# A change to a kernel

A Trainium2 kernel in raw Bass. Each change is traced through the code before it is run; then its result is given, and at the end why.

## The inputs

From the reference program:

~~~python
kernel_name = 'mk_perceiver_d2_seqx_r4_be23e5'
~~~

The reference program's inputs, by name, type and shape:

~~~text
x: float32 [32, 32, 256]
ctx_1024: float32 [32, 257, 256]
L0_xattn_w_q: float32 [256, 256]
L0_xattn_w_k: float32 [256, 256]
L0_xattn_w_v: float32 [256, 256]
L0_xattn_w_o: float32 [256, 256]
L0_xattn_b_o: float32 [256]
L0_attn_norm_w: float32 [256]
L0_attn_W_in: float32 [1024, 256]
L0_attn_conv_w: float32 [512, 1, 4]
L0_attn_conv_b: float32 [512]
L0_attn_W_x: float32 [192, 512]
L0_attn_W_dt: float32 [512, 64]
L0_attn_b_dt: float32 [512]
L0_attn_A_log: float32 [512, 64]
L0_attn_Dp: float32 [512]
L0_attn_W_out: float32 [256, 512]
L0_ffn_g1: float32 [256]
L0_ffn_g2: float32 [256]
L0_ffn_Wq: float32 [256, 256]
L0_ffn_Wkc: float32 [64, 256]
L0_ffn_Wvc: float32 [64, 256]
L0_ffn_Wo: float32 [256, 256]
L0_ffn_Wr: float32 [8, 256]
L0_ffn_expert_bias: float32 [8]
L0_ffn_sW1: float32 [256, 256]
L0_ffn_sW2: float32 [256, 256]
L0_ffn_sW3: float32 [256, 256]
L0_ffn_eW1: float32 [8, 256, 256]
L0_ffn_eW2: float32 [8, 256, 256]
L0_ffn_eW3: float32 [8, 256, 256]
L1_attn_Wq: float32 [256, 256]
L1_attn_Wk: float32 [256, 256]
L1_attn_Wv: float32 [256, 256]
L1_attn_conv_q: float32 [256, 4]
L1_attn_conv_k: float32 [256, 4]
L1_attn_conv_v: float32 [256, 4]
L1_attn_W_init: float32 [1, 16, 16, 16]
L1_attn_ln_gamma: float32 [16]
L1_attn_ln_beta: float32 [16]
L1_attn_Wg: float32 [256, 256]
L1_attn_Wo: float32 [256, 256]
L1_ffn_gate_w: float32 [256, 8]
L1_ffn_gate_b: float32 [8]
L1_ffn_w1: float32 [8, 256, 512]
L1_ffn_b1: float32 [8, 512]
L1_ffn_w2: float32 [8, 512, 256]
L1_ffn_b2: float32 [8, 256]
~~~

## The kernel

This version passes the check below. Parts that the changes do not touch are left out, as marked.

~~~python
from contextlib import ExitStack
import concourse.bass as bass
import numpy as np
from concourse import mybir
ALU = mybir.AluOpType
ACT = mybir.ActivationFunctionType
AX = mybir.AxisListType
F32 = mybir.dt.float32
BF16 = mybir.dt.bfloat16
U32 = mybir.dt.uint32
P = 128
B = 32
L = 32
T = B * L
D = 256
DC = D // P
HALF = 512
NH = T // HALF
TT = T // P
SK = 257
XH = 16
DK = D // XH
# ... lines 23 to 29 left out
BIG = 1e30
# ... lines 31 to 75 left out
    def at(self, name, n):
        return self[name], self.base.get(name, (name, 0))[1] + n
class Chain:
    def __init__(self, eng, sem):
        self.eng, self.sem, self.n = eng, sem, 0
    def link(self, ins):
        self.n += 1
        ins.then_inc(self.sem, 1)
        self.eng.wait_ge(self.sem, self.n)
    def step(self, ins):
        self.n += 1
        ins.then_inc(self.sem, 1)
    def sync(self):
        self.eng.wait_ge(self.sem, self.n)
def build(nc, A, out, first=0, last=5):
    ctx = ExitStack()
    with ctx:
        S = Sems(nc, ctx, first)
        ar = ctx.enter_context(nc.sbuf_tensor("arena", [P, 51 * 1024], F32))
        ps = ctx.enter_context(nc.psum_tensor("ps", [P, 8, HALF], F32))
        dist = nc.dram_tensor("dist", (3, T, 87), F32, kind="Internal").ap()
        def view(off, *shape):
            n = int(np.prod(shape))
            v = ar[:, off:off + n]
            if len(shape) == 1:
                return v
            names = "abcd"[:len(shape)]
            return v.rearrange(f"p ({' '.join(names)}) -> p {' '.join(names)}", **dict(zip(names, shape)))
        def bview(off, *shape):
            n = int(np.prod(shape))
            v = ar[:, off:off + (n + 1) // 2].bitcast(BF16)
            if len(shape) == 1:
                return v
            names = "abcd"[:len(shape)]
            return v.rearrange(f"p ({' '.join(names)}) -> p {' '.join(names)}", **dict(zip(names, shape)))
        K = 1024
        xT = view(0, DC, T)
        CONST = 44 * K
        EXTRA = 46 * K + 64
# ... lines 115 to 119 left out
        identb = bview(CONST + 428, P)
# ... lines 121 to 166 left out
        def norm_act(act, name, src, sq, eps_n, rms=False):
# ... lines 168 to 174 left out
            for h in range(NH):
                act.wait_ge(*S.at(f"{name}_var", h + 1))
                nc.scalar.activation(n_sd[:, 4 * h:4 * h + 4], ps[:, h, 4 * h:4 * h + 4], ACT.Sqrt,
                                     bias=eps[:, eps_n:eps_n + 1]).then_inc(S[f"{name}_sd"], 1)
        def norm_dve(ch, name, src, xc, dst, rms=False, gain=None):
            dve = ch.eng
            if not rms:
                for h in range(NH):
                    dve.wait_ge(*S.at(f"{name}_mean", h + 1))
                    sl = slice(h * HALF, (h + 1) * HALF)
                    nc.vector.tensor_tensor(xc[:, :, sl], src[:, :, sl],
                                            ps[:, h:h + 1, :].broadcast_to([P, DC, HALF]),
                                            ALU.subtract).then_inc(S[f"{name}_xc"], 1)
# ... lines 188 to 191 left out
            for h in range(NH):
                dve.wait_ge(*S.at(f"{name}_bc", h + 1))
                sl = slice(h * HALF, (h + 1) * HALF)
# ... lines 195 to 204 left out
        x0 = dict(
            wq=view(20 * K, DC, D), wk=view(20 * K + 512, DC, D), wv=view(21 * K, DC, D), wo=view(21 * K + 512, DC, D),
            bo=view(22 * K, DC),
            slope=bview(22 * K + 16, 4, P), pos=bview(22 * K + 16 + 256, SK + 1),
# ... lines 209 to 213 left out
            v=[view(27 * K + 512 * j, 2, D) for j in range(2)],
            plast=view(12 * K, 4, B), pick=view(12 * K + 128, 2, P), own=view(12 * K + 384, L),
# ... lines 216 to 227 left out
        def x_loads(sp):
            load(sp, "ld_x", (x0["wq"], A["L0_xattn_w_q"]), (x0["wk"], A["L0_xattn_w_k"]),
                 (x0["wv"], A["L0_xattn_w_v"]), (x0["wo"], A["L0_xattn_w_o"]), (x0["bo"], A["L0_xattn_b_o"]), (x0["cl"], A["ctx_lastT"]),
                 *((x0["slope32"][r:r + 6], A["c_slope"]) for r in (0, 64)), *((x0["pos32"][r:r + 6], A["c_pos"]) for r in (0, 64)),
                 (x0["pick"], A["c_pick"]), (x0["own"], A["c_own"]), shared="loads")
# ... lines 233 to 240 left out
        def x_pe(pe):
# ... lines 242 to 253 left out
            def proj(b, j, i):
# ... lines 255 to 264 left out
                for t in range(2):
                    for k in range(DC):
                        mm = nc.tensor.matmul(ps[:, 6, t * D:(t + 1) * D], cx[:, k, t * P:(t + 1) * P],
                                              x0["wv"][:, k, :], start=(k == 0), stop=(k == 1))
                mm.then_inc(S["x_v"], 1)
            def scores(b, j):
# ... lines 271 to 274 left out
                for c in range(DC):
                    for k in range(2):
                        g, r = 2 * c + k, slice(64 * k, 64 * k + 64)
                        nc.tensor.matmul(ps[:, g, 0:SK], x0["qb"][j][r, g * P:(g + 1) * P], x0["kT"][j][r, c, :],
                                         start=True, stop=False)
                    for k in range(2):
                        g, r = 2 * c + k, slice(64 * k, 64 * k + 6)
# ... lines 282 to 329 left out
        def x_act(act):
            act.wait_ge(*S.at("ld_const", dma_n["ld_const"]))
            norm_act(act, "xn", Xn, Xo, 0)
            def keys(b, j):
                act.wait_ge(*S.at("x_k", b + 1))
                nc.scalar.copy(x0["kT"][j], ps[:, 4:6, 0:SK]).then_inc(S["x_kev"], 1)
            def exps(b, j):
                act.wait_ge(*S.at("x_max", b + 1))
                for g in range(4):
                    nc.scalar.activation(x0["p"][j][:, g, :], ps[:, g, 0:SK], ACT.Exp,
                                         bias=x0["st"][j][:, 0, g:g + 1],
                                         accum_out=x0["st"][j][:, 1, g:g + 1]).then_inc(S["x_exp"], 1)
            def turned(b):
                act.wait_ge(*S.at("x_pt", 2 * b + 1))
                act.wait_ge(*S.at("x_or", b + 1))
                nc.scalar.copy(x0["pT"][:, 0, :], ps[:, 4, :]).then_inc(S["x_pt0ev"], 1)
# ... lines 346 to 359 left out
        def x_dve(ch):
# ... lines 361 to 370 left out
            ch.link(nc.vector.tensor_reduce(x0["par"], hmask.rearrange("p (a i) -> p i a", i=2), AX.X, ALU.add))
            nc.vector.tensor_copy(x0["vl"].rearrange("p c b -> p (c b)"), ps[:, 0, 0:DC * B]).then_inc(S["x_vlast"], 1)
            for r in (slice(0, 6), slice(64, 70)):
# ... lines 374 to 416 left out
            for g in range(4):
                nc.vector.tensor_tensor(x0["spread"][:, g], x0["plast"][:, g, :].unsqueeze(2).broadcast_to([P, B, L]),
                                        x0["own"].unsqueeze(1).broadcast_to([P, B, L]), ALU.mult).then_inc(S["x_spread"], 1)
            outs(B - 1)
            dve.wait_ge(*S.at("x_vlast", 1))
            for g in range(4):
                c, h = g // 2, g % 2
                dve.wait_ge(*S.at("x_last", g + 1))
                ch.link(nc.vector.tensor_tensor(
# ... lines 426 to 430 left out
            for g in range(4):
                m, h = g // 2, g % 2
                dve.wait_ge(*S.at("xw_mm", g + 1))
                ch.link(nc.vector.scalar_tensor_tensor(out=half(xT, m, h), in0=ps[:, g, :], scalar=x0["bo"][:, m:m + 1],
# ... lines 435 to 475 left out
        m_wout = view(SM, IC, D)
# ... lines 477 to 479 left out
        m_diag = view(EXTRA, IC, KW, P)
# ... lines 481 to 484 left out
        TAIL = EXTRA + 2048
# ... lines 486 to 506 left out
        def m_load(sp):
# ... lines 508 to 513 left out
            with nc.allow_non_contiguous_dma(reason="the bias as one row"):
# ... lines 515 to 580 left out
        def m_pe(pe):
# ... lines 582 to 647 left out
            def spread(n, weights, g, t, u):
# ... lines 649 to 651 left out
                for jj in range(2):
                    r = slice(32 * (2 * u + jj), 32 * (2 * u + jj) + 32)
# ... lines 654 to 704 left out
        def m_act(act):
            act.wait_ge(*S.at("ld_m0", dma_n["ld_m0"]))
            for c in range(IC):
                for j in range(KW):
                    nc.scalar.activation(m_diag[:, c, j, :], ident, ACT.Copy,
                                         scale=m_cw[:, c, j:j + 1]).then_inc(S["m_taps"], 1)
# ... lines 711 to 716 left out
            for h in range(NH):
                for c in range(IC):
                    g = IC * h + c
                    act.wait_ge(*S.at("mc_mm", g + 1))
                    nc.scalar.activation(half(m_u, c, h), ps[:, g, :], ACT.Silu,
                                         bias=m_cb1[:, c:c + 1]).then_inc(S["mc_ev_a"], 1)
                act.wait_ge(*S.at("m_dtmm", h + 1))
                nc.scalar.copy(m_dt[0:64, h * HALF:(h + 1) * HALF], ps[0:64, IC * h, :]).then_inc(S["m_dtev"], 1)
                act.wait_ge(*S.at("m_cmm", h + 1))
                per = PAIRS // NH
                for s in range(SEQS):
                    r = slice(NS * s, NS * s + NS)
                    nc.scalar.copy(m_C[r, h * per * L * SEQS:(h + 1) * per * L * SEQS]
# ... lines 730 to 732 left out
                nc.scalar.copy(m_Btok[:, 4 * h:4 * h + 4].rearrange("p q n -> p (q n)"),
# ... lines 734 to 740 left out
                nc.scalar.activation(m_e[:, 4 * h:4 * h + 4], m_e[:, 4 * h:4 * h + 4], ACT.Exp, scale=-1.0).then_inc(S["m_e"], 1)
# ... lines 742 to 746 left out
            nc.scalar.copy(m_EA, ps[:, 3, :]).then_inc(S["m_eaev"], 1)
            def decay(g, t, u):
                act.wait_ge(*S.at("m_use", fill_x(g, t, u) + 1))
                nc.scalar.activation(m_xa[:, u, t % 2], m_xa[:, u, t % 2], ACT.Exp, scale=-1.0).then_inc(S["m_dec"], 1)
            def keep(n):
                v = n // YB
                act.wait_ge(*S.at("m_y", n + 1))
                if v >= 2 and n % YB == 0:
                    act.wait_ge(*S.at(f"m_yk{v % 2}", 32 * (v // 2)))
                nc.scalar.copy(m_ys[:, v % 2, n % YB, :], ps[:, 6 + n % 2, :]).then_inc(S["m_yev"], 1)
            for g in range(GROUPS):
                for t in range(L):
# ... lines 759 to 761 left out
                    if L * g + t >= 2:
                        keep(L * g + t - 2)
            for n in range(L * GROUPS - 2, L * GROUPS):
                keep(n)
        LOG1P = (1.0, -0.49999982118, 0.33332559466, -0.24987269938, 0.19890744985, -0.16105680168,
                 0.12418411672, -0.08244141191, 0.04147793353, -0.01340739243, 0.00203021383)
        def m_dve(ch):
# ... lines 769 to 778 left out
            ch.link(nc.vector.tensor_reduce(two, ident.rearrange("p (j r) -> p r j", r=32)[:, 0:SEQS, :], AX.X, ALU.add))
            nc.vector.tensor_copy(m_sel, two.unsqueeze(2).broadcast_to([P, SEQS, NS])).then_inc(S["m_selok"], 1)
            for h in range(NH):
                e, p = (v[:, 4 * h:4 * h + 4] for v in (m_e, m_p))
                dve.wait_ge(*S.at("m_e", h + 1))
                ch.link(nc.vector.tensor_scalar(p, e, LOG1P[-1], None, ALU.mult))
                for k in range(len(LOG1P) - 2, 0, -1):
                    ch.link(nc.vector.scalar_tensor_tensor(out=p, in0=p, scalar=LOG1P[k], in1=e,
# ... lines 787 to 826 left out
            for g in range(4):
                m, h = g % 2, g // 2
                dve.wait_ge(*S.at("mo_mm", g + 1))
                ch.link(nc.vector.tensor_tensor(half(xT, m, h), half(xT, m, h), ps[:, g, :], ALU.add))
# ... lines 831 to 861 left out
        def router_areas(o):
            return dict(w=view(o, DC, E), b=view(o + 16, E), lg=view(o + 24, TT, E), pr=view(o + 88, TT, E),
                        m8=view(o + 152, TT, E), ix=view(o + 216, TT, E).bitcast(U32), ixf=view(o + 280, TT, E),
                        e1=view(o + 344, TT, E), e2=view(o + 408, TT, E), s=view(o + 472, 4, TT),
                        cT=view(o + 512, T), cS=view(o + 512 + T, T), part=bview(o + 512 + 2 * T, 3, T))
# ... lines 867 to 882 left out
        def route_dve(ch, n, R, renorm):
            dve, ln = ch.eng, ch.link
# ... lines 885 to 891 left out
            v.tensor_tensor(R["lg"], R["lg"], over_e(R["s"][:, 0, :]), ALU.subtract).then_inc(S[n + "_sub"], 1)
# ... lines 893 to 896 left out
            for t in range(TT):
                ch.step(v.max(R["m8"][:, t, :], R["pr"][:, t, :]))
            ch.sync()
            for t in range(TT):
                ch.step(v.max_index(R["ix"][:, t, :], R["m8"][:, t, :], R["pr"][:, t, :]))
# ... lines 902 to 904 left out
            if renorm:
                v.tensor_tensor(R["s"][:, 1, :], w2, w1, ALU.subtract).then_inc(S[n + "_d"], 1)
# ... lines 907 to 911 left out
            for k, (w, e) in enumerate(((w1, "e1"), (w2, "e2"))):
                ln(v.tensor_tensor(R[e], iota8.unsqueeze(1).broadcast_to([P, TT, E]), over_e(R["ixf"][:, :, k]),
                                   ALU.is_equal))
# ... lines 915 to 918 left out
        def route_parts(ch, n, R):
            rest, part = R["cT"], R["part"]
            ch.eng.wait_ge(*S.at(n + "_zero", 1))
            for k in range(3):
# ... lines 923 to 926 left out
                ch.link(ins)
                ch.link(nc.vector.tensor_tensor(R["cS"][0:E, :], rest[0:E, :], part[0:E, k, :], ALU.subtract))
# ... lines 929 to 946 left out
        f_wq, f_wkv, f_wo = view(15 * K, DC, D), view(15 * K + 512, DC, 2 * P), view(16 * K, DC, D)
        f_R = router_areas(17 * K)
        f_w13 = [view(21 * K + 1024 * j, DC, 2 * D) for j in range(2)]
        f_w2 = [view(23 * K + 512 * j, DC, D) for j in range(2)]
# ... lines 951 to 953 left out
        def f_load(sp):
# ... lines 955 to 966 left out
            for g in range(TT):
                sp.dma_start(d_ctx[g], A["ctxT"][:, :, g * (SL * SK):(g + 1) * (SL * SK)]).then_inc(S[f"d_ctx{g % 2}"], 16)
# ... lines 969 to 974 left out
        def f_pe(pe):
# ... lines 976 to 990 left out
            def sc(t):
# ... lines 992 to 995 left out
                for hd in range(4):
                    r = slice(64 * (hd % 2), 64 * (hd % 2) + 64)
# ... lines 998 to 1027 left out
            def up(v, h, j, e):
                for f in range(2):
                    for part in range(2):
                        if not isinstance(v, int) or v or f:
                            pe.wait_ge(*S.at(("fe_sa", "fe_sb")[part], 2 * v + f))
                        for k in range(DC):
                            mm = nc.tensor.matmul(ps[:, 4 + part, :],
                                                  f_w13[j][:, k, part * D + f * P:part * D + (f + 1) * P],
# ... lines 1036 to 1050 left out
            up(0, 0, 1, None)
            up(1, 1, 1, None)
            down(0, 0, 1, True, False)
            def expert_pair(i, first_pair):
                for j in range(2):
                    v = 4 * i + 2 + 2 * j
                    pe.wait_ge(*S.at(f"fe_wt{j}", 32 * i + 32 + 32 * j))
                    up(v, 0, j, 2 * i + j)
                    down(v - 1, 1, 1 - j, first_pair and j == 0, False)
                    up(v + 1, 1, j, 2 * i + j)
# ... lines 1061 to 1065 left out
        def f_act(act):
# ... lines 1067 to 1069 left out
            for n in range(2):
                act.wait_ge(*S.at("f_v", n + 1))
                nc.scalar.copy(f_v[:, 4 * n:4 * n + 4, :].rearrange("p a b -> p (a b)"), ps[:, 6 + n, :])\
                    .then_inc(S["f_vev"], 1)
            for t in range(TT + 1):
                if t < TT:
                    act.wait_ge(*S.at("f_max", t + 1))
                    for hd in range(4):
                        nc.scalar.activation(f_S[t % 2][:, hd, :], f_S[t % 2][:, hd, :], ACT.Exp,
                                             bias=f_st[t % 2][:, 0, hd:hd + 1],
                                             accum_out=f_st[t % 2][:, 1, hd:hd + 1]).then_inc(S["f_exp"], 1)
                if t >= 1:
# ... lines 1082 to 1084 left out
                    nc.scalar.copy(f_pT[(t - 1) % 2], ps[:, 4 + (t - 1) % 2, :]).then_inc(S["f_ptev"], 1)
# ... lines 1086 to 1098 left out
        def f_dve(ch):
# ... lines 1100 to 1109 left out
            def soft(t):
# ... lines 1111 to 1113 left out
                    dve.wait_ge(*S.at("f_pt", t - 1))
                nc.vector.tensor_tensor(f_S[t % 2].rearrange("p (o c) k -> p o c k", o=2),
                                        ps[:, 2 * (t % 2):2 * (t % 2) + 2, 0:2 * P].rearrange("p o (c k) -> p o c k", c=2),
                                        f_neg.unsqueeze(1).unsqueeze(1).broadcast_to([P, 2, 2, P]), ALU.add).then_inc(S["f_sm"], 1)
                dve.wait_ge(*S.at("f_sm", t + 1))
                ch.link(nc.vector.tensor_reduce(st[:, 2, :], f_S[t % 2], AX.X, ALU.max))
                nc.vector.tensor_scalar(st[:, 0, :], st[:, 2, :], -1.0, None, ALU.mult).then_inc(S["f_max"], 1)
            soft(0)
            for t in range(TT):
                if t + 1 < TT:
                    soft(t + 1)
                dve.wait_ge(*S.at("f_exp", 4 * t + 4))
                nc.vector.reciprocal(f_st[t % 2][:, 2, :], f_st[t % 2][:, 1, :]).then_inc(S["f_rec"], 1)
                if t >= 1:
                    heads_out(dve, t - 1)
            heads_out(dve, TT - 1)
            for g in range(4):
                m, h = g // 2, g % 2
                dve.wait_ge(*S.at("fw_mm", g + 1))
                ch.link(nc.vector.tensor_tensor(half(U[1], m, h), half(U[1], m, h),
                                                ps[:, (0, 1, 6, 7)[g], :], ALU.add))
            signal("f2_in")
            norm_dve(ch, "f2", None, U[1], U[2], rms=True, gain=f_g[:, 1, :])
            route_dve(ch, "fr", f_R, True)
            route_parts(ch, "fr", f_R)
            def product(v, r, h, f, e):
                dve.wait_ge(*S.at("fe_sa", r + 1))
                dve.wait_ge(*S.at("fe_ab", 2 * r + 2))
                nc.vector.tensor_tensor(f_sb, f_sa[:, f, :], ps[:, 5, :], ALU.mult).then_inc(S["fe_sb"], 1)
                dve.wait_ge(*S.at("fe_sb", r + 1))
                if not isinstance(v, int) or v >= 2:
                    dve.wait_ge(*S.at("fe_w2", v - 1))
                if e:
                    dve.wait_ge(*S.at("fe_c", v - 1))
                    ins = nc.vector.tensor_tensor(f_h[h][:, f, :], f_sb, ps[:, 6 + h, :], ALU.mult)
                else:
                    ins = nc.vector.tensor_copy(f_h[h][:, f, :], f_sb)
                ins.then_inc(S["fe_h"], 1)
                dve.wait_ge(*S.at("fe_h", r + 1))
            for h in range(NH):
                for f in range(2):
                    product(h, 2 * h + f, h, f, False)
            with dve.Fori(1, E + 1) as i:
                for h in range(NH):
                    for f in range(2):
                        product(2 * i + h, 4 * i + 2 * h + f, h, f, True)
            dve.wait_ge(*S.at("f_res", 1))
            dve.wait_ge(*S.at("fe_w2", 2 * E + 2))
            for g in range(4):
                ch.link(nc.vector.tensor_tensor(half(xT, g // 2, g % 2), half(xT, g // 2, g % 2),
                                                ps[:, g, :], ALU.add))
        def heads_out(dve, t):
            dve.wait_ge(*S.at("f_pv", t + 1))
            for o in range(2):
                r = slice(64 * o, 64 * o + 64)
                nc.vector.tensor_copy(f_o[r, :, t * P:(t + 1) * P],
                                      ps[r, 6 + t % 2, :].rearrange("p (o c q) -> p o c q", c=2, o=2)[:, o, :, :])\
                    .then_inc(S["f_oev"], 1)
        def f_pool(pool):
            route_pool(pool, "fr", f_R, "fn_in")
            for t in range(TT):
                pool.wait_ge(*S.at("f_rec", t + 1))
                nc.gpsimd.tensor_tensor(f_S[t % 2], f_S[t % 2],
                                        f_st[t % 2][:, 2, :].unsqueeze(2).broadcast_to([P, 4, P]),
                                        ALU.mult).then_inc(S["f_norm"], 1)
            pool.wait_ge(*S.at("f2_in", 1))
            nc.gpsimd.tensor_tensor(xT, xT, U[1], ALU.add).then_inc(S["f_res"], 1)
        SEG = 3
        W = -(-SK // SEG)
        WW = W + 1
        SLOTS = L + SEG - 1
        PB = SEG * B
        SL = 4
        d_m2 = U[3]
        d_ctx = [view(28 * K + 2056 * g if g < TT - 1 else EXTRA, DC, SL * SK) for g in range(TT)]
        d_sq = [view(8 * K + 2056 * g, DC, SL * SK) for g in range(TT)]
        d_dt = [view(8 * K + 2056 * TT + 264 * g, SEG, WW) for g in range(TT)]
        d_bb = view(43280, TT)
        d_tm = [view(43296 + 256 * j, D) for j in range(2)]
        d_R = view(2 * K, SLOTS + 1, WW)
# ... lines 1194 to 1203 stand in the diff
        LAST = (SLOTS - 1) // PER - 1
        def turned_to(n):
            e = min(n // PER, LAST)
            return e, (SLOTS - 1 if e == LAST else PER * e + PER - 1) - n
# ... lines 1208 to 1229 stand in the diff
            norm_pe(pe, "dn", xT, U[2])
            def tile(g):
                if g < ACT_SQ:
                    pe.wait_ge(*S.at("d_sq", g + 1))
                else:
                    pe.wait_ge(*S.at("d_ss", g - ACT_SQ + 1))
                if g >= 4:
                    pe.wait_ge(*S.at("d_clip", 2 * g - 6))
                for k in range(DC):
                    for bi in range(SL):
                        own = slice(bi * SK, (bi + 1) * SK)
                        nc.tensor.matmul(ps[32 * bi:32 * bi + 32, g % 4, 0:SK],
                                         d_m2[:, k, g * P + 32 * bi:g * P + 32 * bi + 32],
                                         d_ctx[g][:, k, own], start=(k == 0), stop=False)
                for k in range(DC):
                    for bi in range(SL):
                        own = slice(bi * SK, (bi + 1) * SK)
                        mm = nc.tensor.matmul(ps[32 * bi:32 * bi + 32, g % 4, 0:SK], ones, d_sq[g][:, k, own],
                                              start=False, stop=(k == DC - 1))
                mm.then_inc(S["d_ab"], 1)
            for j in range(2):
                pe.wait_ge(*S.at(f"d_ctx{j}", 16 * TT // 2))
            pe.wait_ge(*S.at("d_m2", 1))
            tile(0)
            pe.wait_ge(*S.at("d_tsq", 1))
            for g in range(TT):
                for k in range(DC):
                    mm = nc.tensor.matmul(ps[:, 4, g:g + 1], U[2][:, k, g * P:(g + 1) * P], ones[:, 0:1],
                                          start=(k == 0), stop=(k == 1))
            mm.then_inc(S["d_bb"], 1)
            for g in range(1, TT):
                tile(g)
            for n in range(SLOTS):
                s = SLOTS - 1 - n
                e, o = turned_to(n)
                if e >= 4 and o == (3 if e == LAST else PER - 1):
                    pe.wait_ge(*S.at("d_mev", e - 3))
                pe.wait_ge(*S.at("d_v", n + 1))
                nc.tensor.transpose(ps[0:W, e % 4, :].bitcast(BF16)[:, o * PB:o * PB + PB],
                                    d_V[0:PB, s, 1:WW], identb[0:PB, 0:PB]).then_inc(S["d_vT"], 1)
            def turn(g):
                pe.wait_ge(*S.at("d_tm", g + 1))
                if g >= 2:
                    pe.wait_ge(*S.at("d_add", g - 1))
                for c in range(DC):
                    mm = nc.tensor.transpose(ps[:, 6 + g % 2, c * P:(c + 1) * P], d_tm[g % 2][:, c * P:(c + 1) * P], ident)
                mm.then_inc(S["d_tr"], 1)
            def expand(g):
                pe.wait_ge(*S.at(f"d_rows{g // 4}", 32 * 4))
                if g >= 2:
                    pe.wait_ge(*S.at("d_tm", g - 1))
                for k in range(SEG):
                    for bi in range(SL):
                        mm = nc.tensor.matmul(ps[32 * bi:32 * bi + 32, 4 + g % 2, 0:D],
                                              d_M[0:W, k:k + L, B * k + SL * g + bi], d_ct[g][0:W, bi, SEG - 1 - k, :],
                                              start=(k == 0), stop=(k == SEG - 1))
                mm.then_inc(S["d_exp"], 1)
            pe.wait_ge(*S.at("d_mev", SLOTS // PER))
            expand(0)
            for g in range(1, TT):
                expand(g)
                turn(g - 1)
            turn(TT - 1)
        def d_act(act):
            def squares(g):
                nc.scalar.activation(d_sq[g], d_ctx[g], ACT.Square).then_inc(S["d_sq"], 1)
            def centred(h):
                act.wait_ge(*S.at("dn_xc", h + 1))
                nc.scalar.activation(U[2][:, :, h * HALF:(h + 1) * HALF], U[1][:, :, h * HALF:(h + 1) * HALF],
                                     ACT.Square).then_inc(S["dn_sq"], 1)
            def deviation(h):
                act.wait_ge(*S.at("dn_var", h + 1))
                nc.scalar.activation(n_sd[:, 4 * h:4 * h + 4], ps[:, h, 4 * h:4 * h + 4], ACT.Sqrt,
                                     bias=eps[:, 0:1]).then_inc(S["dn_sd"], 1)
            def root(g):
                act.wait_ge(*S.at("d_clip", 2 * g + 2))
                nc.scalar.activation(d_dt[g][:, 0, 2:WW], d_dt[g][:, 0, 2:WW], ACT.Sqrt).then_inc(S["d_sqrt"], 1)
                nc.scalar.activation(d_dt[g][:, 1:SEG, 1:WW], d_dt[g][:, 1:SEG, 1:WW], ACT.Sqrt).then_inc(S["d_sqrt"], 1)
            act.wait_ge(*S.at("dn_in", 1))
            for j in range(2):
                act.wait_ge(*S.at(f"d_ctx{j}", 16 * TT // 2))
            squares(0)
            for h in range(NH):
                centred(h)
            squares(1)
            for h in range(NH):
                deviation(h)
            squares(2)
            act.wait_ge(*S.at("dn_out", 2))
            nc.scalar.activation(U[2], U[1], ACT.Square).then_inc(S["d_tsq"], 1)
            squares(3)
            root(0)
# ... lines 1322 to 1330 stand in the diff
                nc.scalar.copy(d_M[0:W, lo:lo + n].rearrange("p s b -> p (s b)"),
                               ps[0:W, e % 4, :].bitcast(BF16)[:, 0:n * PB])\
                    .then_inc(S["d_mev"], 1)
            for n in range(SLOTS - 1):
                act.wait_ge(*S.at("d_v", n + 1))
                for k in range(SEG - 1):
                    nc.scalar.copy(d_E[lane(k), 0:1], d_V[lane(k + 1), SLOTS - 1 - n, W:WW]).then_inc(S["d_choice"], 1)
                if n >= 4 and n % PER == 1:
                    turned(n - 4, PER)
            turned(SLOTS - 4, 4)
            for g in range(TT):
                act.wait_ge(*S.at("d_exp", g + 1))
                if g >= 2:
                    act.wait_ge(*S.at("d_tr", g - 1))
                nc.scalar.copy(d_tm[g % 2], ps[:, 4 + g % 2, 0:D]).then_inc(S["d_tm"], 1)
        def by_lane(n, k):
            return d_F[lane(k), n, 2:].rearrange("p (s m) -> p s m", m=WW)
        def by_slot(n):
            return d_F[0:PB, n, 2:].rearrange("p (s m) -> p s m", m=WW)
        def d_dve(ch):
            dve = ch.eng
            norm_dve(ch, "dn", xT, U[1], U[1])
            nc.vector.tensor_scalar(d_m2, U[1], -2.0, None, ALU.mult).then_inc(S["d_m2"], 1)
            for g in range(TT):
                ch.step(nc.vector.memset(d_dt[g][:, :, 0:1], 0.0))
            ch.sync()
            for g in range(TT):
                ch.step(nc.vector.memset(d_dt[g][:, 0, 1:2], BIG))
            dve.wait_ge(*S.at("d_bb", 1))
            ch.link(nc.vector.tensor_copy(d_bb, ps[:, 4, 0:TT]))
            for g in range(TT):
                dve.wait_ge(*S.at("d_ab", g + 1))
                own = d_bb[:, g:g + 1]
                nc.vector.tensor_scalar(d_dt[g][:, 0, 2:WW], ps[:, g % 4, 0:W - 1], own, 0.0, ALU.add,
                                        ALU.max).then_inc(S["d_clip"], 1)
# ... lines 1366 to 1381 stand in the diff
            ch.step(nc.vector.memset(E_, 0.0))
# ... lines 1383 to 1389 stand in the diff
                nc.vector.tensor_copy(d_least[lane(2), s, 0:1], d_R[lane(1), s, W:WW]).then_inc(S["d_fwd"], 1)
                dve.wait_ge(*S.at("d_fwd", 3 * s + 2))
                dve.wait_ge(*S.at("d_least", s + 1))
# ... lines 1393 to 1407 stand in the diff
            ch.sync()
            for n in range(SLOTS):
                s = SLOTS - 1 - n
                if n:
                    dve.wait_ge(*S.at("d_choice", 2 * n))
                nc.vector.tensor_tensor_scan(V_[:, s], d_F[0:PB, 2, 1 + s * WW:1 + s * WW + WW], E_, 0.0,
                                             ALU.mult, ALU.add).then_inc(S["d_v"], 1)
                if n == SLOTS - 1:
                    break
                dve.wait_ge(*S.at("d_v", n + 1))
                nc.vector.tensor_tensor(VD, V_[:, s].unsqueeze(1).broadcast_to([PB, 2, WW]),
                                        d_F[0:PB, 0:2, 2 + s * WW:2 + s * WW + WW], ALU.mult).then_inc(S["d_bw"], 1)
                dve.wait_ge(*S.at("d_bw", 2 * n + 1))
                nc.vector.tensor_tensor(E_[:, 1:WW], VD[:, 0, 1:WW], VD[:, 1, 0:W], ALU.add).then_inc(S["d_bw"], 1)
                dve.wait_ge(*S.at("d_bw", 2 * n + 2))
            for g in range(TT):
                dve.wait_ge(*S.at("d_tr", g + 1))
                dst = xT[:, :, g * P:(g + 1) * P]
                nc.vector.tensor_tensor(dst, dst, ps[:, 6 + g % 2, 0:D].rearrange("p (c j) -> p c j", c=DC),
                                        ALU.add).then_inc(S["d_add"], 1)
            dve.wait_ge(*S.at("d_add", TT))
        def d_pool(pool):
            pool.wait_ge(*S.at("dn_in", 1))
            for j in range(2):
                pool.wait_ge(*S.at(f"d_ctx{j}", 16 * TT // 2))
            for g in range(ACT_SQ, TT):
                nc.gpsimd.tensor_tensor(d_sq[g], d_ctx[g], d_ctx[g], ALU.mult).then_inc(S["d_ss"], 1)
        t_raw = [U[2], U[3], U[4]]
        t_g = U[5]
        t_x = [U[6], U[7], U[8]]
        t_sq = [U[9], U[10]]
        t_v = view(22 * K, TT, D)
        t_o = view(24 * K, TT, D)
        t_osq = view(18 * K, TT, D)
        t_qm = [view(26 * K + 2048 * j, DC, HPC, P) for j in range(2)]
        t_S = [view(30 * K + 2048 * j, XH, P) for j in range(2)]
        t_w = [view(34 * K + 512 * n, DC, D) for n in range(5)]
        t_W0 = view(37 * K, DC, P)
        t_tril = view(37 * K + 256, P)
        t_cw = view(37 * K + 384, 3, DC, KW)
        t_gam, t_bet = view(37 * K + 512, DK), view(37 * K + 528, DK)
        t_ns = view(38 * K, 2, 2 * P)
        t_rep = view(39 * K, 2, TT, D)
        t_st = view(37 * K + 544, 2, TT * XH)
        TG = TT * XH // NH
        def t_load(sp):
            sp.wait_ge(*S.at("tn_in", 1))
            load(sp, "ld_t", *((t_w[n], A["L1_attn_W" + x]) for n, x in enumerate("qkvgo")), (t_cw, A["L1_attn_conv"]),
                 (t_W0, A["L1_attn_W_init"]), (t_tril, A["c_tril"]),
                 (t_gam, A["L1_attn_ln_gamma"]), (t_bet, A["L1_attn_ln_beta"]), shared="loads")
        def t_pe(pe):
            norm_pe(pe, "tn", xT, U[2])
            pe.wait_ge(*S.at("tn_out", 2))
            pe.wait_ge(*S.at("ld_t", dma_n["ld_t"]))
            dense_pe(pe, "tp", [(P, [(t_w[n][:, k, m * P:(m + 1) * P], half(U[1], k, h)) for k in range(DC)])
                                for n in range(4) for m in range(DC) for h in range(NH)], "a" * 16, list(range(8)))
            pe.wait_ge(*S.at("tp_ev_a", 16))
            for n in range(4):
                pe.wait_ge(*S.at("t_sq", n + 1))
                for t in range(TT):
                    o = (n // 2) * P + t * XH + (n % 2) * HPC
                    mm = nc.tensor.matmul(ps[:, 4, o:o + HPC], t_sq[n // 2][:, n % 2, t * P:(t + 1) * P], hmask,
                                          start=True, stop=True)
            mm.then_inc(S["t_ss"], 1)
            pe.wait_ge(*S.at("t_root", 1))
            pe.wait_ge(*S.at("t_silu", 6))
            for t in range(TT):
                for c in range(DC):
                    o = (t % 2) * D + c * P
                    mm = nc.tensor.transpose(ps[:, 4 + (t // 2 + 1) % 4, o:o + P], t_x[2][:, c, t * P:(t + 1) * P], ident)
                if t % 2:
                    mm.then_inc(S["t_vT"], 1)
            pe.wait_ge(*S.at("t_rn", 1))
            for g in range(8):
                n, c, h = g // 4, (g // 2) % 2, g % 2
                if g >= 4:
                    pe.wait_ge(*S.at("t_qk", g - 3))
                for t in range(4 * h, 4 * h + 4):
                    mm = nc.tensor.transpose(ps[:, g % 4, (t % 4) * P:(t % 4 + 1) * P],
                                             t_rep[:, n, t, c * P:(c + 1) * P], ident)
# ... lines 1488 to 1533 left out
        def t_act(act):
            norm_act(act, "tn", U[1], U[2], 0)
            for g in range(16):
# ... lines 1537 to 1539 left out
                nc.scalar.copy(half(dst, m, h), ps[:, g % 8, :]).then_inc(S["tp_ev_a"], 1)
# ... lines 1541 to 1550 left out
            nc.scalar.activation(t_ns[:, 0, :], ps[:, 4, 0:2 * P], ACT.Sqrt, bias=eps[:, 3:4]).then_inc(S["t_root"], 1)
            silu(4)
            silu(5)
            for n in range(4):
                act.wait_ge(*S.at("t_vT", n + 1))
                nc.scalar.copy(t_v[:, 2 * n:2 * n + 2, :].rearrange("p a b -> p (a b)"), ps[:, 4 + (n + 1) % 4, :])\
                    .then_inc(S["t_vev"], 1)
            def evict(t):
                act.wait_ge(*S.at("t_om", t + 1))
                nc.scalar.copy(t_o[:, t, :], ps[:, 4 + t % 2, 0:D]).then_inc(S["t_oev"], 1)
            def squares(h):
                act.wait_ge(*S.at("t_cen", h + 1))
                own = slice(TT // NH * h, TT // NH * (h + 1))
                nc.scalar.activation(t_osq[:, own, :], t_o[:, own, :], ACT.Square).then_inc(S["t_osq"], 1)
            def deviation(h):
                act.wait_ge(*S.at("t_var", h + 1))
                nc.scalar.activation(t_st[:, 1, h * TG:(h + 1) * TG], t_st[:, 0, h * TG:(h + 1) * TG], ACT.Sqrt,
                                     bias=eps[:, 0:1], scale=1.0 / DK).then_inc(S["t_sd"], 1)
# ... lines 1569 to 1576 left out
        def t_dve(ch):
            dve, ln = ch.eng, ch.link
# ... lines 1579 to 1581 left out
            for n in range(6):
# ... lines 1583 to 1588 left out
                for s in range(1, KW):
                    ins = v.scalar_tensor_tensor(out=y3[:, :, s:], in0=x3[:, :, :L - s],
# ... lines 1591 to 1617 left out
            def centre(h):
# ... lines 1619 to 1622 left out
                v.tensor_tensor(o4, o4, wide(stat(1, h)), ALU.subtract).then_inc(S["t_cen"], 1)
# ... lines 1624 to 1665 left out
        g_w2 = [view(23 * K + 1024 * j, FC, D) for j in range(2)]
        g_b1 = [view(25 * K + 16 * j, FC) for j in range(2)]
        g_b2 = view(25 * K + 64, D)
# ... lines 1669 to 1683 left out
        def g_pe(pe):
# ... lines 1685 to 1688 left out
            def up(v, h, j, e):
# ... lines 1690 to 1714 left out
            def expert_pair(i, first_pair):
                for j in range(2):
                    v = 4 * i + 2 * j
                    pe.wait_ge(*S.at(f"ge_wt{j}", 48 * i + 48))
                    up(v, 0, j, 2 * i + j)
                    if not (first_pair and j == 0):
                        down(v - 1, 1, 1 - j, False)
                    up(v + 1, 1, j, 2 * i + j)
# ... lines 1723 to 1727 left out
        def g_act(act):
            norm_act(act, "gn", U[1], U[2], 0)
            route_act(act, "gr", f_R, False)
            def relu(r, f, j):
# ... lines 1732 to 1734 left out
                nc.scalar.activation(g_sa[:, f % 2, :], ps[:, 4 + f % 2, :], ACT.Relu,
                                     bias=g_b1[j][:, f:f + 1]).then_inc(S["ge_sa"], 1)
# ... lines 1737 to 1744 left out
        def g_dve(ch):
# ... lines 1746 to 1764 left out
            for g in range(4):
                ch.link(nc.vector.tensor_tensor(half(xT, g // 2, g % 2), half(xT, g // 2, g % 2),
# ... lines 1767 to 1785 left out
        def _(dve):
            ch = Chain(dve, S["dve_own"])
            dve.wait_ge(*S.at("ld_const", dma_n["ld_const"]))
            ch.link(nc.vector.tensor_copy(identb, ident))
# ... lines 1790 to 1811 left out
def constants():
# ... lines 1813 to 1819 left out
    c = {
        "c_ident": np.eye(P, dtype=np.float32),
        "c_mean": np.full((P, P), 1.0 / D, np.float32),
# ... lines 1823 to 1839 left out
    c["c_neg"] = np.where(tok[:, None] == tok[None], 0.0, -BIG).astype(np.float32)
    c["c_tril"] = ((tok[:, None] == tok[None]) & (p[:, None] <= p[None])).astype(np.float32)
    return c
def layout(inputs):
    a = {}
    a["x"] = feat(np.asarray(inputs["x"]).reshape(T, D))
    ctx = np.asarray(inputs["ctx_1024"])
    a["ctxT"] = feat(ctx.reshape(B * SK, D))
# ... lines 1848 to 1875 left out
    back = np.concatenate([ctx[:, ::-1], np.zeros((B, 3 * rt - SK, D), np.float32)], axis=1)
    a["ctx_rows"] = np.ascontiguousarray(back.reshape(B, 3, rt, D).transpose(2, 0, 1, 3))
    pre = "L1_attn_"
    for x in "qkvgo":
        a[pre + "W" + x] = feat(inputs[pre + "W" + x])
# ... lines 1881 to 1897 left out
def kernel(**inputs):
# ... lines 1899 to 1908 left out
    return np.ascontiguousarray(got.transpose(2, 1, 0).reshape(B, L, D))
~~~

## The check

Each version is built for the chip and then run in the instruction-level simulator with its race detector on. The run must end, and the outputs must be finite and agree with the reference within bounds. A version can fail by a data race, a semaphore race, a deadlock, NaN or inf, wrong values, a read of memory that it has not written, or a refusal by the build. The simulator fills memory that was never written with NaN and refuses most reads of bytes that still belong to an earlier tile.

## Change 1, to the kernel above

~~~diff
--- before.py
+++ after.py
@@ -1194,10 +1194,11 @@
         d_E, d_VD = view(5093, WW), view(5093 + WW, 2, WW)
         d_F = bview(5376, 3, 2 + SLOTS * WW)
         d_V = bview(9816, SLOTS, WW)
+        d_stay = bview(11296, SLOTS, WW)
         d_least = view(12776, SLOTS, WW)
-        d_D = view(EXTRA + 2056, SLOTS, WW)
+        d_D = view(28 * K, SLOTS, SEG * WW)
         d_M = view(12776, SLOTS, PB)
-        d_ct = [view(18696 + 3072 * g, SL, SEG, D) for g in range(TT)]
+        d_ct = [view(o, SL, SEG, D) for o in (*(16 * K + 3072 * g for g in range(4)), 37 * K, EXTRA, 28 * K, 31 * K)]
         ACT_SQ = 5
         TINY = 1e-30
         PER = 3
@@ -1208,22 +1209,17 @@
         def lane(k):
             return slice(B * k, B * k + B)
         def d_load(sp):
-            def keep(g):
+            sp.wait_ge(*S.at("d_ab", 5))
+            for g in range(TT):
                 sp.wait_ge(*S.at("d_sqrt", 2 * g + 2))
-                sp.dma_start(dist[:, g * P:(g + 1) * P].rearrange("k p i -> p k i"), d_dt[g]).then_inc(S[f"d_out{g % 2}"], 16)
-            def back(g):
-                sp.wait_ge(*S.at(f"d_out{g % 2}", 16 * (g // 2) + 16))
-                for k in range(SEG):
-                    r = slice(B * k + SL * g, B * k + SL * g + SL)
-                    sp.dma_start(d_D[r, k:k + L].rearrange("p j i -> p (j i)"),
-                                 dist[k, g * P:(g + 1) * P].rearrange("(b j) i -> b (j i)", j=L)).then_inc(S["d_back"], 16)
-            keep(0)
-            for g in range(1, TT):
-                keep(g)
-                back(g - 1)
-            back(TT - 1)
-            sp.wait_ge(*S.at("d_ab", TT))
+                for bi in range(SL):
+                    b = SL * g + bi
+                    sp.dma_start(d_D[b:b + 1, 0:L], d_dt[g][L * bi:L * bi + L].rearrange("p k i -> p (k i)"))\
+                        .then_inc(S["d_back"], 16)
+            sp.wait_ge(*S.at("d_back", 16 * B))
             for g in range(TT):
+                if g == TT - 2:
+                    sp.wait_ge(*S.at("d_fwd", 3 * SLOTS))
                 for r in (slice(0, 80), slice(80, W)):
                     sp.dma_start(d_ct[g][r], A["ctx_rows"][r, g * SL:g * SL + SL]).then_inc(S[f"d_rows{g // 4}"], 16)
         def d_pe(pe):
@@ -1322,9 +1318,14 @@
             squares(4)
             for g in range(1, TT):
                 root(g)
+            act.wait_ge(*S.at("d_back", 16 * B))
+            nc.scalar.copy(d_D[lane(1), 1:1 + L // 2, 0:WW], d_D[lane(0), 0:L // 2, WW:2 * WW]).then_inc(S["d_out0"], 1)
             for s in range(SLOTS):
                 act.wait_ge(*S.at("d_fwd", max(3 * s, 1)))
                 nc.scalar.copy(d_least[lane(1), s, 0:1], d_R[lane(0), s, W:WW]).then_inc(S["d_least"], 1)
+            act.wait_ge(*S.at("d_sort", 1))
+            nc.scalar.activation(by_slot(2)[:, :, 1:WW], d_stay[0:PB, :, 1:WW], ACT.Copy, bias=1.0,
+                                 scale=-1.0).then_inc(S["d_out1"], 1)
             def turned(first, n):
                 lo, (e, _) = SLOTS - first - n, turned_to(first)
                 act.wait_ge(*S.at("d_vT", first + n))
@@ -1366,16 +1367,16 @@
                 nc.vector.tensor_scalar(d_dt[g][:, 1:SEG, 1:WW],
                                         ps[:, g % 4, W - 1:SK].rearrange("p (k i) -> p k i", i=W), own, 0.0, ALU.add,
                                         ALU.max).then_inc(S["d_clip"], 1)
-            R, least, D_ = d_R[0:PB], d_least[0:PB], d_D[0:PB]
+            R, least, D_ = d_R[0:PB], d_least[0:PB], d_D[0:PB, :, 0:WW]
             E_, VD, V_ = d_E[0:PB], d_VD[0:PB], d_V[0:PB]
             lf, dg, up = (by_slot(n) for n in range(3))
             ch.step(nc.vector.memset(R[:, 0, :], BIG))
             ch.step(nc.vector.memset(d_least[lane(0), :, 0:1], BIG))
             for k in range(SEG):
                 if k:
-                    ch.step(nc.vector.memset(d_D[lane(k), 0:k], BIG))
+                    ch.step(nc.vector.memset(d_D[lane(k), 0:k, 0:WW], BIG))
                 if k < SEG - 1:
-                    ch.step(nc.vector.memset(d_D[lane(k), k + L:SLOTS], BIG))
+                    ch.step(nc.vector.memset(d_D[lane(k), k + L:SLOTS, 0:WW], BIG))
             ch.step(nc.vector.memset(d_F[0:PB, :, 0:2], 0.0))
             for v in (lf, dg, up):
                 ch.step(nc.vector.memset(v[:, :, 0:1], 0.0))
@@ -1383,7 +1384,10 @@
             ch.sync()
             ch.step(nc.vector.memset(d_E[lane(SEG - 1), 1:2], 1.0))
             ch.link(nc.vector.memset(d_R[lane(0), 0, 1:2], 0.0))
-            dve.wait_ge(*S.at("d_back", 16 * SEG * TT))
+            dve.wait_ge(*S.at("d_back", 16 * B))
+            ch.step(nc.vector.tensor_copy(d_D[lane(2), 2:2 + L, 0:WW], d_D[lane(0), 0:L, 2 * WW:3 * WW]))
+            ch.link(nc.vector.tensor_copy(d_D[lane(1), 1 + L // 2:1 + L, 0:WW], d_D[lane(0), L // 2:L, WW:2 * WW]))
+            dve.wait_ge(*S.at("d_out0", 1))
             for s in range(SLOTS):
                 prev = R[:, s]
                 nc.vector.tensor_tensor(least[:, s, 1:WW], prev[:, 1:WW], prev[:, 0:W], ALU.min).then_inc(S["d_fwd"], 1)
@@ -1393,15 +1397,15 @@
                 nc.vector.tensor_tensor_scan(R[:, s + 1], least[:, s], D_[:, s], BIG,
                                              ALU.min, ALU.add).then_inc(S["d_fwd"], 1)
                 dve.wait_ge(*S.at("d_fwd", 3 * s + 3))
-            own = slice(1, WW)
+            own, stay = slice(1, WW), d_stay[0:PB]
             ch.step(nc.vector.tensor_tensor(dg[:, :, W:0:-1], R[:, 0:SLOTS, 0:W], R[:, 0:SLOTS, own], ALU.is_le))
             ch.link(nc.vector.tensor_tensor(least[:, :, own], R[:, 1:SLOTS + 1, 0:W], least[:, :, own], ALU.subtract))
-            ch.link(nc.vector.scalar_tensor_tensor(out=up[:, :, own], in0=dg[:, :, own], scalar=-TINY,
-                                                   in1=least[:, :, W:0:-1], op0=ALU.mult, op1=ALU.is_ge))
-            ch.step(nc.vector.scalar_tensor_tensor(out=lf[:, :, own], in0=dg[:, :, own], scalar=0.0,
-                                                   in1=up[:, :, own], op0=ALU.is_equal, op1=ALU.is_gt))
-            ch.sync()
-            ch.link(nc.vector.tensor_tensor(dg[:, :, own], dg[:, :, own], up[:, :, own], ALU.is_gt))
+            nc.vector.scalar_tensor_tensor(out=stay[:, :, own], in0=dg[:, :, own], scalar=-TINY,
+                                           in1=least[:, :, W:0:-1], op0=ALU.mult, op1=ALU.is_lt).then_inc(S["d_sort"], 1)
+            dve.wait_ge(*S.at("d_sort", 1))
+            ch.link(nc.vector.tensor_tensor(dg[:, :, own], dg[:, :, own], stay[:, :, own], ALU.mult))
+            ch.link(nc.vector.tensor_tensor(lf[:, :, own], stay[:, :, own], dg[:, :, own], ALU.subtract))
+            dve.wait_ge(*S.at("d_out1", 1))
             for k in range(SEG - 1):
                 for v in (1, 2):
                     ch.step(nc.vector.tensor_copy(by_lane(v, k)[:, 0:SLOTS - 1, 0:1], by_lane(v, k + 1)[:, 1:SLOTS, W:WW]))
~~~

### Trace

1. The diff, hunk by hunk.
 - Layout: adds `d_stay` (bf16, word 11296); moves `d_D` to 28K with rows of SEG*WW; gives `d_ct` eight new offsets.
 - `d_load`: drops the `dist` round trip. It waits `d_ab` 5 and `d_sqrt`, copies `d_dt` to `d_D` in 32 DMAs on `d_back`, and adds a `d_fwd` wait before row loads 6 and 7.
 - `d_act`: one lane-1 copy (`d_out0`), and `up` from `d_stay` (`d_out1`) after `d_sort`.
 - `d_dve`, first part: `D_` and the memsets take columns 0:WW; two lane copies and a `d_out0` wait are added.
 - `d_dve`, last part: `stay`, `dg` and `lf` get new formulas, with a wait on `d_out1`.

2. Constants: W=86, WW=87, SLOTS=34, PB=96, TT=8, B=32, EXTRA=47168. Word ranges:
 - `d_R` 2048..5093, `d_E`/`d_VD` to 5354, `d_F` 5376..9816, `d_V` 9816..11295.
 - `d_stay` 11296..12775, `d_least` 12776..15734, `d_M` 12776..16040.
 - `d_D` is 34*261=8874 words, 28672..37546.
 - `d_ct[0..3]` 16384..28672, `d_ct[4]` 37888..40960, `d_ct[5]` 47168..50240, `d_ct[6]` 28672..31744, `d_ct[7]` 31744..34816.
 The arena has 52224 words. The new names collide only with `d_sq` (8192..24640), `d_dt` (24640..26752), `d_ctx`, and `d_D` under `d_ct[6..7]`.

3. Can a `d_back` DMA overwrite context that is still being read? Slots 0..31 end at 28672+8352=37024. `d_ctx[4]` starts at 36896 and `d_ctx[5]` at 38952, so contexts 0..4 are hit. `sp.wait_ge(*S.at("d_ab", 5))` means tile(4) has finished. Each of tiles 0..4 waited for `d_sq` g+1, so the ScalarE reads are also over. Pool squares only g=5..7. The value 5 is exact. The DVE memsets of `d_D` follow its loop through `d_ab` 8.

4. Is each `d_dt` final when copied? `d_sqrt` 2g+2 is reached after root(g), which waits `d_clip` 2g+2. The column memsets precede the `ch.link` of `d_bb`, whose wait covers every earlier step. The DMA source is 32 partitions by 261 elements; the destination is one partition by 32 by 261, with dim 0 the partition on both sides. No later dimension steps partitions, which is the form the Trainium skill asks of SBUF-side DMA. The destination has a leading size-1 dimension that the source lacks. Counts agree (8352), and whether the builder objects is not visible here. Batch b=4g+bi comes from rows 32bi..32bi+31 of tile g, which is the right (b, j) order; b runs 0 to 31.

5. `d_back` receives 32*16=512, and SP, ACT and DVE all wait for exactly `16 * B`=512. No partial count is consumed, so the many DMAs in flight on one semaphore cannot satisfy a wait early. The Trainium skill says only the full increment means landed data, and only the full sum is used.

6. Is every `D_` element written before the scan?
 - Lane 0: slots 0..31 by DMA, 32..33 by memset.
 - Lane 1: slot 0 memset, 1..16 by ACT (source slots 0..15, columns 87:174), 17..32 by DVE (source 16..31), 33 memset.
 - Lane 2: slots 0..1 memset, 2..33 by DVE from columns 174:261.
 DVE and ACT write disjoint slots. The second DVE copy is a `link`, so both DVE copies finish. `dve.wait_ge(*S.at("d_out0", 1))` closes the ACT half. Columns 87:261 of partitions 32..95 are never read, as `D_` stops at WW. Partition starts of 0, 32 and 64 with one tensor input resemble `d_least[lane(2)...]` from `d_R[lane(1)...]`, and every lane is 32 partitions.

7. Do the row loads land on live bytes? `d_ct[0..3]` cover `d_sq[3..7]` tails and `d_dt`. SP has waited `d_sqrt` 16, which implies `d_clip` 16, hence DVE past `d_ab` 8: PE is finished with all squares and contexts. `d_back` 512 ends the DMA reads of `d_dt`. `d_least` and `d_M` stop below 16384. `d_ct[4]` starts after `d_D` ends; `d_ct[5]` covers the retired `d_ctx[7]`. So the removed wait for `d_ab` TT is covered transitively.
 For g=6 and 7, SP waits `d_fwd` 102. The loop posts three per slot (min, lane copy, scan); the last scan makes 3*34=102, and it is the last reader of `d_D`. ACT's read precedes it through `d_out0`. Rows 0:86 match `0:W` in expand. Each `d_rows` semaphore gets 4*2*16=128, equal to `32 * 4`.

8. Deadlock? SP needs `d_ab` 5 then roots; PE's tiles need `d_clip`, `d_sq`, `d_ss`, none from SP. ACT waits `d_back` only after root(7), and SP supplies it with no help from later ACT work. DVE's first forward slot needs `d_out0`, which ACT posts before its `d_least` loop. The slot-0 ACT wait is 1 and the last is 99, both reached before DVE needs `d_least` s+1. Then DVE posts `d_sort`, ACT posts `d_out1`, and DVE continues. SP's `d_fwd` wait holds only rows 6 and 7, needed by PE after the backward pass. No cycle.

9. Are the masks equal to before? Old `up` = (-TINY*dg >= least); `stay` = (-TINY*dg < least) is its complement for finite values. Sums of BIG stay within a few times 1e30, far from overflow. Old `dg` = dg > up = dg and not up = `dg*stay`. Old `lf` = (dg==0) > up = not dg and not up = `stay - dg*stay`. All four (dg, up) pairs agree: (0,0) gives lf 1; (1,0) gives dg 1; the up=1 pairs give 0 and 0. ACT gives `up` = 1 - stay, exact in bf16.

10. Order of those writes: `least` subtraction is a `link`, so the comparison reads finished data. `d_sort` 1 is waited on by both engines. ACT reads `stay` and writes plane 2 columns 1:87, while DVE writes planes 1 and 0. The column-0 memsets are disjoint. The lane copies of plane 2 follow `dve.wait_ge(*S.at("d_out1", 1))`. `d_stay` column 0 is unwritten, but every reader starts at 1. `d_stay`'s bytes lie in `d_sq[1..2]`, retired by `d_ab` 8. `d_M` reuses `d_least` bytes only after `d_v` values, later than the comparison.

11. Operands: ScalarE Copy with immediate scale and bias computes scale*in+bias; SBUF bf16 both sides is legal. DVE's two-input ops start at partition 0 on both inputs. The list defining semaphores is left out, so `d_sort`'s declaration, and any base count for reused `d_out0`/`d_out1`, cannot be checked.

12. Weighing: no printed line yields a fault. The riskiest new access is the DMA into `d_D` over `d_ctx[0..4]`, closed by the `d_ab` 5 wait; next is `d_ct[6..7]` over `d_D`, closed by `d_fwd` 102. Residual doubt sits in the unseen semaphore list and the DMA shape check. The forecast is a pass.

Verdict before the run: it passes the check (chance of passing: 80 in 100).

### Result

The version passed the check. It also gave the right result on a Trainium2 chip.

## Why change 1 passed

A near version failed with a data race:

~~~text
RaceCondition: Single-core race (core 0)
WRITE(arena) without proper synchronization with prior op READ(arena) that updates d_back to 16, but this WRITE only waited on d_back >= 0. Both are SDMA packets (numbered per (queue, engine) ring, over the whole run, in the order their producers registered them): prior is packets on HWDGE queue of SP (qSPDynamicHW) engines 0,1,2,3,4,5,6,7,8,9,10,11,12,13,14,15 (#281 on engine 0); current is packets on HWDGE queue of SP (qSPDynamicHW) engines 0,1,2,3,4,5,6,7,8,9,10,11,12,13,14,15 (#317 on engine 0): the two DMAs spray these bytes over their engines differently (or the simulator does not know w [cut]
[cut]
~~~

From that version to this one:

~~~diff
--- before.py
+++ after.py
@@ -1217,5 +1217,5 @@
                     sp.dma_start(d_D[b:b + 1, 0:L], d_dt[g][L * bi:L * bi + L].rearrange("p k i -> p (k i)"))\
                         .then_inc(S["d_back"], 16)
-            sp.wait_ge(*S.at("d_ab", TT))
+            sp.wait_ge(*S.at("d_back", 16 * B))
             for g in range(TT):
                 if g == TT - 2:
~~~

The weakest point is the reuse of `d_dt` bytes by the context rows. `d_dt` occupies words 24640..26752. The new `d_ct[2]` (22528..25600) and `d_ct[3]` (25600..28672) lie over it, while the 32 copies `sp.dma_start(d_D[b:b + 1, 0:L], d_dt[g]...)` read it. Both the reads and the row loads are issued from SP. The Trainium skill's DMA page states that nothing orders DMAs across the 16 DMA engines, that a shared queue is no substitute for a wait, and that the ordering an author has is the full completion count. The message says that these two DMAs spray the bytes over their engines differently. `sp.wait_ge(*S.at("d_back", 16 * B))`, value 512, supplies it before any row load.

The near version had `sp.wait_ge(*S.at("d_ab", TT))` there. That adds nothing: `d_sqrt` 16 already follows `d_clip` 16, which follows `d_ab` 8. It says nothing about the copies. The message reports exactly this: an SP-queue WRITE(arena) that "only waited on d_back >= 0" against a READ(arena) that "updates d_back to 16". That value fits the first copy, whose source is `d_dt[0]` at 24640, so the writer is likely the load of `d_ct[2]`; the printed part names no tile.

`d_ct[6]` and `d_ct[7]` over `d_D` need the separate wait `d_fwd` 102, met by the last scan.

The trace in hindsight. The forecast was right. Step 7 decided it: "`d_back` 512 ends the DMA reads of `d_dt`" is the line whose absence made the near version race. Step 12 ranked other accesses as riskiest, though step 7 had closed this one. Recounted and correct: 32*16=512, 3*34=102, 4*2*16=128, `d_D` ending at 37546, `d_ctx[4]` starting at 36896. Step 9's size for sums of `BIG` is an estimate, not derived. The pass settles step 4's doubt about the size-1 leading dimension and step 11's about `d_sort` and the base counts, the first rested on the builder's rules, which are not shown, and the second on lines left out.

To carry over. When a buffer is re-placed over the source of earlier DMAs, check that the issuing queue waits for those DMAs' full completion count before the overwriting DMA, since a shared queue does not order them where the two spray the bytes over their engines differently, and a wait on a compute engine's semaphore does not where that engine had not waited for that count, directly or through another engine.
